# A change to a kernel

A Trainium2 kernel in raw Bass. Each change is traced through the code before it is run; then its result is given, and at the end why.

## The inputs

From the reference program:

~~~python
kernel_name = 'mk_decoder_preln_d1_seqx_r8_f31f26'
~~~

The reference program's inputs, by name, type and shape:

~~~text
x: float32 [16, 128, 128]
ctx_512: float32 [16, 128, 64]
L0_attn_A_log: float32 [128, 16]
L0_attn_D_param: float32 [128]
L0_attn_Wd: float32 [128, 128]
L0_attn_bd: float32 [128]
L0_attn_WB: float32 [128, 16]
L0_attn_bB: float32 [16]
L0_attn_WC: float32 [128, 16]
L0_attn_bC: float32 [16]
L0_attn_Wr: float32 [128, 4]
L0_attn_br: float32 [4]
L0_attn_up_w: float32 [4, 128, 512]
L0_attn_up_b: float32 [4, 512]
L0_attn_down_w: float32 [4, 512, 128]
L0_attn_down_b: float32 [4, 128]
L0_attn_ln_w: float32 [128]
L0_attn_ln_b: float32 [128]
L0_xattn_Wq: float32 [128, 128]
L0_xattn_bq: float32 [128]
L0_xattn_Wk: float32 [64, 128]
L0_xattn_bk: float32 [128]
L0_xattn_Wv: float32 [64, 128]
L0_xattn_bv: float32 [128]
L0_ffn_wg: float32 [128, 8]
L0_ffn_fc1_w: float32 [8, 512, 128]
L0_ffn_fc1_b: float32 [8, 512]
L0_ffn_fc2_w: float32 [8, 512, 128]
L0_ffn_fc2_b: float32 [8, 128]
L0_ffn_ln_gamma: float32 [128]
L0_ffn_ln_beta: float32 [128]
~~~

## The kernel

This version passes the check below. Parts that the changes do not touch are left out, as marked.

~~~python
from contextlib import ExitStack
import concourse.bass as bass
from concourse import mybir
ALU = mybir.AluOpType
ACT = mybir.ActivationFunctionType
AX = mybir.AxisListType
F32 = mybir.dt.float32
BF16 = mybir.dt.bfloat16
U32 = mybir.dt.uint32
I32 = mybir.dt.int32
P = 128
TILES = 16
GT = 4
PG = TILES // GT
GW = GT * P
SIZES = (4, 4, 4, 4)
G = len(SIZES)
START = [sum(SIZES[:g]) for g in range(G)]
TOKENS = TILES * P
NS = 16
UNITS = G * NS
CTXD = 64
E1 = 4
E2 = 8
FT = 4
HID = FT * P
# ... lines 27 to 35 left out
EQ = LATE0 // GW
QN = SLOTS // GW
ROW = P + 1
# ... lines 39 to 41 left out
CLIP_DB = 2.0
CLIP_H = 100.0
LOW = -3.0e38
# ... lines 45 to 50 stand in the diff
def downs(g, e):
    return 4 * START[g] + e * SIZES[g]
def pre_at(k, step):
    p, r = divmod(k - PRE0 - step, NS)
    return p if r == 0 and 0 <= p < PG else None
# ... lines 56 to 61 stand in the diff
    at_step = [slots[step] for slots in KV_SLOTS]
    return at_step.index(k) if k in at_step else None
# ... lines 64 to 75 stand in the diff
    return range(0, START[2]) if g == 1 else tiles_of(g)
def count_at(k, step):
    g = att_at(k, step)
# ... lines 79 to 85 stand in the diff
def firsts_at(k):
    found = []
    for g in range(1, G):
        first = next(s for s in range(NS * (G + 3)) if places_at(s) == g)
        for n, i in enumerate(counted(g)):
            if k == first + (n // 2 if g < G - 1 else 0):
                found.append((g, i))
# ... lines 93 to 100 stand in the diff
    with ExitStack() as st:
        def sb(name, shape, dt=F32):
            return st.enter_context(nc.sbuf_tensor(name, shape, dt))
        def sem(name):
            return st.enter_context(nc.semaphore(name))
# ... lines 106 to 111 left out
        yD = sb("yD", [P, TOKENS])
        acc = sb("acc", [P, TILES, P])
# ... lines 114 to 117 left out
        z0 = sb("z0", [P, GW])
# ... lines 119 to 122 left out
        am = sb("am", [P, GT, P])
        a = sb("a", [P, A_RING, GT, P])
        by_gate = a[:].rearrange("p k j n -> p (k j) n")
        h = sb("h", [P, H_RING, GW])
        hc = sb("hc", [P, HC_RING, GW])
        hid2 = sb("hid2", [P, 2, FT, CAP])
        hid = hid2[:, :, :, 0:GW]
        hid1 = hid2[:].rearrange("p a t n -> p (a t n)")[:, 0:E2 * FT * P].rearrange(
            "p (e t n) -> p e t n", e=E2, t=FT)
        w1 = sb("w1", [P, E1, HID])
        w2 = sb("w2", [P, E1, FT, P])
        fb_b = w1[:, 0:2, :].rearrange("p a (e d) -> p (a e) d", d=P)
        fc1T = sb("fc1T", [P, E2, HID])
        fc2 = sb("fc2", [P, E2, FT, P])
        fc1raw = hid2[:].rearrange("p a b c -> p (a b c)")[:, 0:E2 * HID].rearrange(
# ... lines 138 to 143 stand in the diff
        yslot = sb("yslot", [P, 2, GW])
        first_y = yD[:, :].rearrange("p (i d) -> p i d", d=P)
        second_y = xT[:, :].rearrange("p (i d) -> p i d", d=P)
        blank = yslot[:].rearrange("p b n -> p (b n)")[:, 0:GT * ROW].rearrange("p (j n) -> p j n", n=ROW)
        token = sb("token", [P, TILES], I32)
        pos = sb("pos", [P, 2, TILES])
        posu = sb("posu", [P, 2, TILES], U32)
# ... lines 151 to 170 left out
        ident = sb("ident", [P, P])
        ident_bf = sb("ident_bf", [P, P], BF16)
        tri = sb("tri", [P, P], BF16)
        ones_bf = sb("ones_bf", [P, P], BF16)
        selid = sb("selid", [3 * NROW, NROW], BF16)
        iota8 = sb("iota8", [P, 8])
        nhalf = sb("nhalf", [P, TILES])
        vecs = sb("vecs", [NVEC, P])
        cols = sb("cols", [P, NVEC])
# ... lines 180 to 205 left out
        ixf = sb("ixf", [P, 2, TILES, 8])
# ... lines 207 to 209 left out
        rz = sb("rz", [P, 2, TILES])
# ... lines 211 to 224 left out
        bank = [st.enter_context(nc.psum_tensor(f"bank{i}", [P, GW], F32)) for i in range(8)]
        C_BANK, MIX_BANK, DOWN_BANK, ATT_BANK = 1, 2, 5, 7
        PRE_BANK = MIX_BANK
# ... lines 228 to 233 stand in the diff
        dve_done = sem("dve_done")
        slow_done = sem("slow_done")
        const_done, pool_step = sem("const_done"), sem("pool_step")
# ... lines 237 to 257 left out
        gT_ps, gT_done, init_ps, init_done = sem("gT_ps"), sem("gT_done"), sem("init_ps"), sem("init_done")
        up_ps, hid_done, dn_ps = sem("up_ps"), sem("hid_done"), sem("dn_ps")
# ... lines 260 to 263 left out
        up1_ps, hid1_done, dn1_ps = sem("up1_ps"), sem("hid1_done"), sem("dn1_ps")
        ld_xe = [sem(f"ld_xe{k}") for k in range(2)]
        xeT_ps, xeT_done = sem("xeT_ps"), sem("xeT_done")
# ... lines 267 to 272 stand in the diff
        N_CONST = 13
        at = {}
        def quad(t, p):
            return t[:, p * GW:(p + 1) * GW]
        def quads(p):
            return slice(p * GT, (p + 1) * GT)
        def width(g):
            return SIZES[g] * P
        def grp(t, g):
            return t[:, START[g] * P:START[g] * P + width(g)]
        def gsl(g):
            return slice(START[g], START[g] + SIZES[g])
# ... lines 285 to 288 left out
        def count_bank(g):
            return ATT_BANK if g < G - 2 else C_BANK
        def drive_of(k):
            return bank[B_BANKS[k % 2]][:, 0:width(k // NS)]
        def state_of(k):
            return h[:, k % H_RING, 0:width(k // NS)]
        def decay_of(k):
# ... lines 296 to 301 stand in the diff
        def _(v):
            n = [0]
            def do(ins):
                ins.then_inc(dve_done, 1)
                n[0] += 1
                return n[0]
            def link(ins):
                v.wait_ge(dve_done, do(ins))
            def ln_stats(src, sl, g, k):
                for i in range(sl.start, sl.stop):
                    do(v.bn_stats(stats[:, i, :], src[:, i, :]))
# ... lines 313 to 388 left out
            def scan(k, clipped):
                v.wait_ge(dve_done, at["b", k])
                v.wait_ge(a_done, k + 1)
                if k >= H_RING:
                    v.wait_ge(dve_done, at["hc", k - H_RING])
# ... lines 394 to 401 left out
            def scan_clipped(k):
# ... lines 403 to 406 left out
                def step(ins):
# ... lines 408 to 456 left out
            def inverse_sum(g, k):
                sl = csl(g) if k else gsl(g)
                v.wait_ge(ex_done[k], g if k else g + 1)
                v.wait_ge(dve_done, at["ixf", k, g])
                link(v.tensor_reduce(zs[:, k, sl], ex[:, k, sl, 0:8], AX.X, ALU.add))
                link(v.reciprocal(rz[:, k, sl], zs[:, k, sl]))
            def gate_first(g):
                sl = gsl(g)
                inverse_sum(g, 0)
                link(one_hot(gate[:, sl, :], sl, 0, 0))
                do(v.tensor_tensor(gate[:, sl, :], gate[:, sl, :],
                                   rz[:, 0, sl].unsqueeze(2).to_broadcast([P, SIZES[g], 8]), ALU.mult))
                at["gate", g] = n[0]
            def add_expert(g, e):
                v.wait_ge(dn_ps, downs(g, e + 1))
                v.wait_ge(init_done, g + 1)
                v.wait_ge(dve_done, at["acc", g, e - 1] if e else at["gate", g])
                for j, i in enumerate(tiles_of(g)):
# ... lines 475 to 480 stand in the diff
                at["nmx", g] = n[0]
            def add_attention(g):
                v.wait_ge(p_done, g + 1)
                link(v.reciprocal(rps[:, gsl(g)], psums[:, gsl(g)]))
                v.wait_ge(o_ps, g + 1)
                v.wait_ge(biased[4], g + 1)
                for j, i in enumerate(tiles_of(g)):
                    do(v.scalar_tensor_tensor(x_tok[:, i, :], bank[ATT_BANK][:, j * P:(j + 1) * P],
                                              rps[:, i:i + 1], x_tok[:, i, :], ALU.mult, ALU.add))
# ... lines 490 to 500 left out
            def choices(g):
                sl = csl(g)
                v.wait_ge(dve_done, at["ixf", 1, g])
# ... lines 504 to 519 left out
            def places(g):
# ... lines 521 to 523 left out
                cum = bank[count_bank(g)][:, 0:2 * ng * 8].rearrange("p (r i e) -> p r i e", r=2, i=ng)
                tot = bank[count_bank(g)][:, 2 * ng * 8:4 * ng * 8].rearrange("p (r i e) -> p r i e", r=2, i=ng)
# ... lines 526 to 565 left out
            def early_seconds():
# ... lines 567 to 582 left out
                link(v.tensor_scalar(from_top[:], taken[:], -1.0, float(EARLY), ALU.mult, ALU.add))
                link(v.tensor_tensor(from_top[:], from_top[:], off[:, seen, 1, :], ALU.min))
                link(v.scalar_tensor_tensor(from_top[:], from_top[:], float(LATE - 1), home[:], ALU.add, ALU.add))
            def late_spots(g):
                sl = gsl(g)
                v.wait_ge(dve_done, n[0])
                for r, base in enumerate((from_low, from_top)):
                    do(v.tensor_tensor(ahead[:, sl, :] if r else loc[:, 0, sl, :], oh[:, r, sl, :],
                                       base[:].unsqueeze(1).to_broadcast([P, SIZES[g], 8]), ALU.mult))
                v.wait_ge(dve_done, n[0])
                for r, src in enumerate((loc[:, 0, sl, :], ahead[:, sl, :])):
                    do(v.tensor_reduce(spot[:, r, sl], src, AX.X, ALU.add))
# ... lines 595 to 601 stand in the diff
                    ln_stats(x_tok, quads(0), 0, 0)
                if k == PRE0 + 1:
                    decays()
# ... lines 605 to 611 left out
                if (g := pre_at(k, 12)) is not None:
                    bound_state(g)
                if (g := pre_at(k, 14)) is not None:
# ... lines 615 to 622 stand in the diff
                if (g := att_at(k, 2)) is not None:
                    add_normed(g)
                if (g := att_at(k, 3)) is not None:
                    ln_stats(x_tok, gsl(g), g, 2)
                if (g := att_at(k, 9)) is not None:
                    row_max(g)
                if (g := att_at(k, 13)) is not None:
                    add_attention(g)
                    ln_stats(x_tok, gsl(g), g, 3)
# ... lines 632 to 641 left out
                if k == SECONDS_SLOT:
# ... lines 643 to 645 left out
            def slot(k, clipped=False):
                if 0 <= k < UNITS:
                    scan(k, clipped)
                if 0 <= k + 1 < UNITS and k >= 0:
                    drive(k + 1)
                if 1 <= k <= UNITS:
                    read_out(k - 1)
                around(k)
# ... lines 654 to 659 stand in the diff
            drive(0)
            def units_of(p):
                return range(NS * p, NS * (p + 1) if p < PG - 1 else UNITS)
            def scan_groups(p):
                flag = v.value_load(flags[0:1, p:p + 1], min_val=0, max_val=1)
# ... lines 665 to 703 left out
            def take_out(t):
                e, j = t // LT, t % LT
                v.wait_ge(dn2_ps, t + 1)
                if j == 0:
                    v.wait_ge(y_sent[e % 2], 16 * GT * (e // 2 + 1))
                do(v.tensor_tensor(yslot[:, e % 2, j * P:(j + 1) * P], bank[4 + t % 2][:, 0:P],
                                   fb_b[:, e, :], ALU.add))
                at["yslot", t] = n[0]
# ... lines 712 to 717 left out
            v.wait_ge(acc_done, G)
            v.wait_ge(biased[3], G)
# ... lines 720 to 756 left out
        def _(sp):
            def load(dst, src, done):
                sp.dma_start(dst, src).then_inc(done, 16)
# ... lines 760 to 771 left out
            load(w2[:], down_w.rearrange("e (t p) d -> p e t d", p=P), ld_moe1)
            sp.wait_ge(const_done, N_CONST)
            load(bias1[0:E1, :], down_b, ld_moe1)
            load(wr_sb[:], Wr, ld_w2)
            load(br_b[:], everywhere(br, E1), ld_w2)
            load(wq_sb[:], Wq, ld_w2)
            load(wk_sb[:], Wk, ld_w2)
            load(wv_sb[:], Wv, ld_w2)
            load(wg_sb[:], wg, ld_w2)
            load(ctx_tok[:], ctx.rearrange("b t d -> t b d"), ld_ctx)
            load(fc2[:], fc2_w.rearrange("e (t p) d -> p e t d", p=P), ld_fc)
            for q in range(QN):
# ... lines 784 to 794 stand in the diff
                    sp.wait_ge(dve_done, at["dest", e - 2])
                low = LATE0 + e * LATE
                sp.dma_start(xe_tok[:, e % 2, :, :], slots_in[low:low + LATE, :].rearrange(
                    "(j p) d -> p j d", p=P)).then_inc(ld_xe[e % 2], 16)
            for k in range(2):
                sp.wait_ge(y_sent[k], 16 * GT * (QN // 2))
            for g in range(PG):
                for r, dst in enumerate((first_y, second_y)):
                    sp.dma_start(dst[:, quads(g), :], y_rows[r * TOKENS + g * GW:r * TOKENS + (g + 1) * GW, :]
                                 .rearrange("(j p) d -> p j d", p=P)).then_inc(ld_y[g], 16)
            for q in range(PG):
                sp.wait_ge(dve_done, at["out", q])
                sp.dma_start(out[quads(q)].rearrange("b t d -> t b d"), acc[:, quads(q), :]).then_inc(stored, 16)
            sp.wait_ge(stored, 16 * PG)
        @block.gpsimd
        def _(pool):
            made = [0]
            def step(ins):
# ... lines 813 to 851 left out
            def inverse_root(sl, g, k):
# ... lines 853 to 861 left out
                pool.tensor_tensor(nmr[:, sl], nmr[:, sl], rstd[:, sl], ALU.mult).then_inc(rstd_done[k], 1)
# ... lines 863 to 876 left out
                part(2, bcm).then_inc(parts_done, 1)
            def dispatch(r, i):
# ... lines 879 to 884 stand in the diff
                    pool.wait_ge(y_started, pre_of(g) + 1)
                else:
                    pool.wait_ge(summed, k)
                pool.wait_ge(dve_done, at["hc", k])
                pool.tensor_tensor(grp(yD, g), grp(yD, g), read_of(k), ALU.add).then_inc(summed, 1)
            for k in range(FIRST_SLOT, LAST_SLOT + 1):
                if 0 <= k - 1 < UNITS:
# ... lines 892 to 902 left out
                if (g := pre_at(k, 7)) is not None:
                    pool.wait_ge(sp_ln, g + 1)
                    pool.wait_ge(relu_done, g + 1)
                    pool.tensor_tensor(quad(delta, g), quad(delta, g), z1[:], ALU.add).then_inc(delta_done, 1)
                if (g := pre_at(k, 8)) is not None:
                    pool.wait_ge(delta_done, g + 1)
                    pool.wait_ge(xT_done[0], g + 1)
                    pool.tensor_tensor(quad(u, g), quad(delta, g), quad(xT, g), ALU.mult).then_inc(u_done, 1)
                if (g := pre_at(k, 11)) is not None:
                    pool.wait_ge(dve_done, at["boundmax", g])
                    pool.wait_ge(absx_done, g + 1)
                    pool.tensor_tensor(z2[:], z2[:], absx[:], ALU.mult).then_inc(w_done, 1)
                if (g := att_at(k, 0)) is not None:
                    inverse_root(gsl(g), g, 1)
                if (g := att_at(k, 3)) is not None:
                    inverse_root(gsl(g), g, 2)
                if (g := att_at(k, 5)) is not None:
                    pool.wait_ge(normed[2], g + 1)
                    add_bias(gsl(g), 4)
                if (g := att_at(k, 13)) is not None:
                    inverse_root(gsl(g), g, 3)
                if (g := att_at(k, 14)) is not None:
                    pool.wait_ge(normed[3], g + 1)
# ... lines 926 to 931 stand in the diff
                    if i == START[G - 1]:
                        pool.wait_ge(scattered, 16 * 2 * START[G - 1])
# ... lines 934 to 937 left out
                    if i == TILES - 1:
                        pool.wait_ge(dve_done, at["pos", 1, g])
                        for second_of in tiles_of(g):
                            dispatch(1, second_of)
                if k in SECONDS_PARTS:
# ... lines 943 to 945 left out
            def send(half, j, to):
                pool.indirect_dma_start(y_rows[:], bass.IndirectOffsetOnAxis(ap=to, axis=0),
                                        yslot[:, half, j * P:(j + 1) * P], None, bounds_check=2 * TOKENS - 1,
                                        oob_is_err=False).then_inc(y_sent[half], 16)
# ... lines 950 to 963 left out
        def _(act):
            def load(dst, src, done):
                act.dma_start(dst, src).then_inc(done, 16)
# ... lines 967 to 973 left out
            act.activation(cols[:], bank[ATT_BANK][:, 0:NVEC], ACT.Copy).then_inc(cols_done, 1)
            act.wait_ge(cols_done, 1)
            act.wait_ge(const_done, N_CONST)
            def turn(k, g, dst, b):
                act.wait_ge(xT_ps[k], g + 1)
                act.activation(dst, bank[b][:, 0:dst.shape[-1]], ACT.Copy).then_inc(xT_done[k], 1)
# ... lines 980 to 987 left out
            def normalize(k, g, sl, dst, src):
                act.wait_ge(rstd_done[k], min(g, 1) + 1 if k == 0 else g + 1)
                for i in range(sl.start, sl.stop):
                    ins = act.activation(dst[:, i, :], src[:, i, :], ACT.Identity, bias=nmr[:, i:i + 1],
                                         scale=rstd[:, i:i + 1])
                ins.then_inc(normed[k], 1)
            def exp_scores(g, k):
                sl = csl(g) if k else gsl(g)
                act.wait_ge(dve_done, at["dif", k, g])
                act.activation(ex[:, k, sl, :], dif[:, k, sl, :], ACT.Exp).then_inc(ex_done[k], 1)
            def silu(g, i):
                e, f = i // FT, i % FT
                m = g * E1 + e
                act.wait_ge(up_ps, m * FT + f + 1)
                if f == 0 and m >= 2:
# ... lines 1003 to 1008 stand in the diff
                if (g := att_at(k, 1)) is not None:
                    normalize(1, g, gsl(g), acc, acc)
                if (g := att_at(k, 4)) is not None:
                    normalize(2, g, gsl(g), xn, x_tok)
                if (g := att_at(k, 14)) is not None:
                    normalize(3, g, gsl(g), xn, x_tok)
                if (g := pre_at(k, 4)) is not None:
                    act.wait_ge(sp_exp, 2 * g + 1)
                    act.activation(z0[:], z0[:], ACT.Exp, scale=-1.0).then_inc(sp_exp, 1)
                if (g := mix_at(k, 3)) is not None:
# ... lines 1019 to 1025 left out
                if (g := att_at(k, 10)) is not None:
                    act.wait_ge(dve_done, at["nmx", g])
                    for j, i in enumerate(tiles_of(g)):
                        act.activation(xn[:, i, :], bank[ATT_BANK][:, j * P:(j + 1) * P], ACT.Exp,
                                       bias=nmx[:, i:i + 1], accum_out=psums[:, i:i + 1]
                                       ).then_inc(p_done if j == SIZES[g] - 1 else p_step, 1)
# ... lines 1032 to 1037 left out
                if (g := pre_at(k, 4)) is not None:
# ... lines 1039 to 1041 left out
                    act.activation(z1[:], z0[:], ACT.Ln, bias=1.0).then_inc(sp_ln, 1)
# ... lines 1043 to 1048 left out
                if (g := pre_at(k, 3)) is not None:
# ... lines 1050 to 1052 left out
                    act.activation(z0[:], bank[MIX_BANK][:], ACT.Abs,
                                   bias=cols[:, C_BD:C_BD + 1]).then_inc(sp_exp, 1)
                    act.activation(quad(delta, g), bank[MIX_BANK][:], ACT.Relu,
                                   bias=cols[:, C_BD:C_BD + 1]).then_inc(relu_done, 1)
                if (g := pre_at(k, 7)) is not None:
# ... lines 1058 to 1060 left out
                    act.activation(rows[:, g % 2, :], bank[PRE_BANK][0:3 * NROW, 0:GW // 2].bitcast(BF16),
                                   ACT.Copy).then_inc(rows_done, 1)
                if (g := pre_at(k, 6)) is not None:
                    act.wait_ge(sp_ln, g + 1)
                    act.activation(absx[:], quad(xT, g), ACT.Abs).then_inc(absx_done, 1)
# ... lines 1066 to 1071 stand in the diff
                if (g := mix_at(k, 8)) is not None:
                    act.wait_ge(init_ps, g + 1)
                    act.activation(acc[:, gsl(g), :], tiles3(bank[MIX_BANK][:, 0:width(g)]), ACT.Copy).then_inc(init_done, 1)
                if (g := kv_at(k, 0)) is not None:
                    act.wait_ge(ctxT_ps, g + 1)
                    act.activation(ctxT[:, 0:width(g)], bank[MIX_BANK][0:CTXD, 0:width(g)], ACT.Copy).then_inc(ctxT_done, 1)
                if (g := kv_at(k, 1)) is not None:
                    act.wait_ge(k_ps, g + 1)
                    if g == G - 1:
                        act.wait_ge(dve_done, at["bound", PG - 1])
                    act.activation(keys(g), bank[MIX_BANK][:, 0:width(g)], ACT.Identity,
                                   bias=cols[:, C_BK:C_BK + 1]).then_inc(k_done, 1)
                if (g := kv_at(k, 2)) is not None:
                    act.wait_ge(v_ps, g + 1)
                    act.activation(values(g), tiles3(bank[MIX_BANK][:, 0:width(g)]), ACT.Copy).then_inc(v_done, 1)
                if (g := att_at(k, 5)) is not None:
                    turn(1, g, grp(xT, g), ATT_BANK)
                if (g := att_at(k, 6)) is not None:
                    act.wait_ge(q_ps, g + 1)
                    act.activation(grp(yD, g), bank[ATT_BANK][:, 0:width(g)], ACT.Identity,
                                   bias=cols[:, C_BQ:C_BQ + 1]).then_inc(q_done, 1)
                if (g := att_at(k, 11)) is not None:
                    act.wait_ge(pT_ps, g + 1)
                    act.activation(grp(xT, g), bank[ATT_BANK][:, 0:width(g)], ACT.Copy).then_inc(pT_done, 1)
# ... lines 1096 to 1103 stand in the diff
                               ).then_inc(early_T, 1)
            for e in range(E2):
                for f in range(FT):
                    act.wait_ge(up1_ps, e + 1)
                    act.activation(hid1[:, e, f, :], bank[UP_BANKS[e % 2]][:, f * P:(f + 1) * P], ACT.Silu,
                                   bias=cols[:, C_FCB + e * FT + f:C_FCB + e * FT + f + 1]).then_inc(hid1_done, 1)
            def copy_expert(e):
                act.wait_ge(xeT_ps, e + 1)
                if e >= 2:
                    act.wait_ge(up2_ps, FT * (e - 1))
                act.activation(xeT[:, e % 2, :], bank[6 + e % 2][:], ACT.Copy).then_inc(xeT_done, 1)
# ... lines 1115 to 1121 left out
            for e in range(E2):
                for f in range(FT):
# ... lines 1124 to 1129 left out
                    act.activation(hid2[:, e % 2, f, 0:LATE], bank[m % 4][:],
                                   ACT.Silu, bias=cols[:, C_FCB + m:C_FCB + m + 1]).then_inc(hid2_done, 1)
# ... lines 1132 to 1142 left out
        def _(pe):
            pe.wait_ge(const_done, N_CONST)
            pe.wait_ge(ld_vec, 16 * N_VEC)
            pe.transpose(bank[ATT_BANK][:, 0:NVEC], vecs[:], ident[0:NVEC, 0:NVEC]).then_inc(cols_ps, 1)
            read = {MIX_BANK: None, C_BANK: (dve_done, at["hc", UNITS - 1]), ATT_BANK: (cols_done, 1)}
            def claim(b, reader):
                if read[b]:
                    pe.wait_ge(*read[b])
                read[b] = reader
                return bank[b]
# ... lines 1153 to 1162 left out
            def send_C(k):
                if k:
                    pe.wait_ge(dve_done, at["hc", k - 1])
                broadcast_row(C_BANK, NS + k % NS, k // NS, C_ps)
            def broadcast_row(b, row, g, done):
# ... lines 1168 to 1170 left out
                pe.matmul(bank[b][:, 0:width(g)], selid[:, row:row + 1].to_broadcast([3 * NROW, P]),
                          rows[:, p % 2, at_col:at_col + width(g)],
                          start=True, stop=True).then_inc(done, 1)
            def up(g, i):
                e, f = i // FT, i % FT
                m = (g * E1 + e) * FT + f
                if m >= 2:
                    pe.wait_ge(hid_done, m - 1)
                pe.matmul(bank[UP_BANKS[f % 2]][:, 0:width(g)], w1[:, e, f * P:(f + 1) * P], grp(yD, g),
                          start=True, stop=True).then_inc(up_ps, 1)
            def down(g, e, j):
                m = g * E1 + e
                pe.wait_ge(hid_done, (m + 1) * FT)
                if j == 0 and m:
                    pe.wait_ge(dve_done, at["acc", (m - 1) // E1, (m - 1) % E1])
                for f in range(FT):
# ... lines 1187 to 1192 stand in the diff
                if (g := pre_at(k, 3)) is not None:
                    o = claim(MIX_BANK, (relu_done, g + 1))
                    pe.wait_ge(ld_w, 16 * N_W)
                    pe.wait_ge(xT_done[0], g + 1)
                    pe.matmul(o[:], wd_sb[:], quad(xT, g), start=True, stop=True).then_inc(z_ps, 1)
                if (g := pre_at(k, 4)) is not None:
                    o = claim(PRE_BANK, (dve_done, at["bc", g]))
# ... lines 1200 to 1218 left out
                if (g := pre_at(k, 13)) is not None:
                    o = claim(PRE_BANK, (dve_done, at["worst", g]))
                    pe.wait_ge(dve_done, at["bound", g])
                    pe.transpose(o[0:1, 0:P], bound[:, g:g + 1], ident[:]).then_inc(worst_ps, 1)
                if 0 <= (e := k - FC_SLOT) < E2:
                    o = claim(ATT_BANK, (fcT_done, e + 1))
                    pe.wait_ge(ld_fc, 16 * N_FC)
                    for f in range(FT):
                        ins = pe.transpose(o[:, f * P:(f + 1) * P], fc1raw[:, e, f, :], ident[:])
                    ins.then_inc(fcT_ps, 1)
                if k >= 0:
                    around_attention(k)
# ... lines 1231 to 1237 stand in the diff
                        up(g, i)
            def around_mixture(k):
                if (g := mix_at(k, 0)) is not None:
                    o = claim(MIX_BANK, (dve_done, at["lg", 0, g]))
                    pe.wait_ge(ld_w2, 16 * N_W2)
                    for j in range(SIZES[g]):
                        i = START[g] + j
                        if j == 0:
                            pe.wait_ge(summed, NS * (g + 1))
# ... lines 1247 to 1252 stand in the diff
                    for j in range(SIZES[g]):
                        ins = pe.transpose(o[0:8, j * P:(j + 1) * P], gate[:, START[g] + j, :], ident[:])
                    ins.then_inc(gT_ps, 1)
                for half in range(2):
                    if (g := mix_at(k, 7 + half)) is None:
                        continue
                    o = bank[MIX_BANK] if half else claim(MIX_BANK, (init_done, g + 1))
                    if half == 0:
                        pe.wait_ge(gT_done, g + 1)
                    for j in range(half * SIZES[g] // 2, (half + 1) * SIZES[g] // 2):
                        i = START[g] + j
                        pe.matmul(o[:, j * P:(j + 1) * P], yD[:, i * P:(i + 1) * P], ident[:],
                                  start=True, stop=False)
                        ins = pe.matmul(o[:, j * P:(j + 1) * P], gT[:, j * P:(j + 1) * P], bias1[:],
                                        start=False, stop=True)
                    if half:
# ... lines 1269 to 1276 stand in the diff
                    if e % GT == 0:
                        pe.wait_ge(dve_done, at["h", UNITS - 2 + e // GT])
                    ins = pe.transpose(bank[B_BANKS[e // GT]][:, e % GT * P:(e % GT + 1) * P],
                                       xe_early[:, e, 0:P], ident[:])
                    if e % GT == GT - 1:
                        ins.then_inc(early_ps, 1)
            def around_attention(k):
                if (g := kv_at(k, 0)) is not None:
                    o = claim(MIX_BANK, (ctxT_done, g + 1))
                    pe.wait_ge(ld_ctx, 16)
                    for j in range(SIZES[g]):
                        ins = pe.transpose(o[0:CTXD, j * P:(j + 1) * P], ctx_tok[:, START[g] + j, :], ident[:])
# ... lines 1289 to 1342 left out
            for k in range(FIRST_SLOT, LAST_SLOT + 1):
# ... lines 1344 to 1352 left out
                if 0 <= k and k + 1 < UNITS:
                    send_C(k + 1)
            def early_down(e):
                pe.wait_ge(hid1_done, FT * (e + 1))
                if e == GT:
                    claim(MIX_BANK, None)
                for f in range(FT):
# ... lines 1360 to 1366 stand in the diff
                for f in range(FT):
                    if e >= 2 and f == 0:
                        pe.wait_ge(hid1_done, FT * (e - 1))
                    ins = pe.matmul(bank[UP_BANKS[e % 2]][:, f * P:(f + 1) * P], fc1T[:, e, f * P:(f + 1) * P],
# ... lines 1371 to 1375 left out
            def turn_expert(e):
                pe.wait_ge(ld_xe[e % 2], 16 * (e // 2 + 1))
                if e == 0:
                    pe.wait_ge(hid1_done, FT * E2)
# ... lines 1380 to 1398 left out
            def expert_down(e, tiles=range(LT)):
                pe.wait_ge(hid2_done, FT * (e + 1))
# ... lines 1401 to 1429 left out
            pe.wait_ge(acc_done, G)
# ... lines 1431 to 1458 left out
~~~

## The check

Each version is built for the chip and then run in the instruction-level simulator with its race detector on. The run must end, and the outputs must be finite and agree with the reference within bounds. A version can fail by a data race, a semaphore race, a deadlock, NaN or inf, wrong values, a read of memory that it has not written, or a refusal by the build. The simulator fills memory that was never written with NaN and refuses most reads of bytes that still belong to an earlier tile. The race detector takes semaphore waits and drains, with what follows from them, as order. Queue order serves between TensorE's matmuls and transposes, except in the row-tile case below; on another engine it does not order a compute instruction's write after an earlier compute instruction's read, whatever the distance. It also counts as data races, when nothing orders them, two engines on one PSUM bank and 32-partition quadrant, reads included; two matmuls from different row tiles of one tiling mode into one bank and quadrant; and two Pool instructions in which different Q7 cores both read or both write the same 16 partitions, the cores being counted from each operand's start partition. A wait on an engine's compute instruction covers its earlier compute instructions. Most reads of SBUF or PSUM bytes last written under another tensor's name are refused, padding included.

## Change 1, to the kernel above

~~~diff
--- before.py
+++ after.py
@@ -45,6 +45,10 @@
 C_UPB, C_FCB, C_BD, C_D, C_BQ, C_BK = 0, 16, 48, 49, 50, 51
 NVEC = 52
 A_RING, A_BATCH, HC_RING, H_RING = 8, 4, 3, 3
+DENSE = G - 1
+MT = GT + E1 - 1
+W_RING = E1
+FULL = GT
 PRE0 = -NS
 def tiles_of(g):
     return range(START[g], START[g] + SIZES[g])
@@ -56,6 +60,9 @@
 def mix_at(k, step):
     g, r = divmod(k - NS - 1 - step, NS)
     return g if r == 0 and 0 <= g < G else None
+def dense_at(k, step):
+    g = mix_at(k, step)
+    return g if g != DENSE else None
 KV_SLOTS = [[NS * (g + 1) + r for r in (11, 12, 14)] for g in range(G - 2)]
 KV_SLOTS += [[NS * (G - 1) + r for r in (3, 5, 6)], [NS * (G - 1) + r for r in (10, 14, 15)]]
 def kv_at(k, step):
@@ -64,12 +71,13 @@
 LATE_STEPS = {0: 0, 1: 0, 2: 1, 3: 1, 4: 2, 5: 3, 6: 4, 7: 5, 9: 6, 10: 6, 11: 7, 12: 8, 13: 9, 14: 10, 15: 11,
               16: 12, 17: 13, 18: 13, 19: 14, 20: 15, 21: 16, 22: 17}
 LATE_PLACES = 20
+LAST_LAG = 16
 def att_at(k, step):
     for g in range(G):
         at_step = step if g < G - 2 else LATE_STEPS[step]
         if step >= 21 and g == G - 2:
             at_step = LATE_PLACES + step - 21
-        if k == NS * (g + 1) + 22 + at_step:
+        if k == NS * (g + 1) + (22 if g < G - 1 else LAST_LAG) + at_step:
             return g
     return None
 def counted(g):
@@ -79,7 +87,7 @@
     return None if g == 0 else g
 FIRSTS_SLOT = NS * G + 22
 SECONDS_SLOT = FIRSTS_SLOT + 1
-SECONDS_PARTS = {SECONDS_SLOT + 1: range(0, 2), SECONDS_SLOT + 3: range(2, 10), FIRSTS_SLOT + 9: range(10, 12)}
+SECONDS_PARTS = {SECONDS_SLOT + 1: range(0, 2), NS * G + LAST_LAG + LATE_STEPS[14]: range(2, 12)}
 def places_at(k):
     return G - 2 if k == FIRSTS_SLOT else next(
         (g for g in range(1, G) if g != G - 2 and att_at(k, 21) == g), None)
@@ -93,8 +101,17 @@
     return found
 FC_SLOT = 7
 FIRST_SLOT = PRE0
-LAST_SLOT = NS * G + 22 + LATE_STEPS[22]
-EARLY_SLOT = NS * G + 22 + LATE_STEPS[20]
+LAST_SLOT = NS * G + LAST_LAG + LATE_STEPS[22]
+EARLY_SLOT = NS * G + LAST_LAG + LATE_STEPS[20]
+CHOOSE_SLOT, COUNT_SLOT, SORT_SLOT, ROWS_SLOT, TURN_SLOT, TILE_SLOT, BACK_SLOT, ADD_SLOT = 66, 67, 68, 69, 72, 73, 78, 79
+def ups_at(k):
+    return [j for j in range(2 * (k - TILE_SLOT), 2 * (k - TILE_SLOT) + 2) if 0 <= j < MT]
+def downs_at(k):
+    done = [j - 1 for j in ups_at(k) if j]
+    return done + [MT - 1] if MT - 1 in ups_at(k) else done
+def half_of(j):
+    return 0 if j < GT else 1
+HALVES = ((0, GT), (GT, MT))
 def decoder_layer(nc, x, ctx, A_log, D_param, Wd, bd, WB, bB, WC, bC, Wr, br, up_w, up_b, down_w,
                   down_b, ln_w, ln_b, Wq, bq, Wk, bk, Wv, bv, wg, fc1_w, fc1_b, fc2_w, fc2_b,
                   ln_gamma, ln_beta, out):
@@ -138,6 +155,29 @@
             "p (e t d) -> p e t d", e=E2, t=FT)
         xe_early = sb("xe_early", [P, E2, ROW])
         xe_tok = sb("xe_tok", [P, 2, LT, ROW])
+        xs_tok = xe_early[:].rearrange("p e n -> p (e n)")[:, 0:MT * P].rearrange("p (j d) -> p j d", d=P)
+        ys = xe_tok[:].rearrange("p b j n -> p (b j n)")[:, 0:MT * P].rearrange("p (j d) -> p j d", d=P)
+        xsT = h[:].rearrange("p r n -> p (r n)")[:, 0:MT * P].rearrange("p (j n) -> p j n", n=P)
+        yraw = z0[:].rearrange("p (j d) -> p j d", d=P)
+        back = am
+        srt_in = nc.dram_tensor("srt_in", [MT * P, P], F32)
+        srt_out = nc.dram_tensor("srt_out", [MT * P, P], F32)
+        oh1 = sb("oh1", [P, GT, E1])
+        oh1_bf = sb("oh1_bf", [P, GT, E1], BF16)
+        off1 = sb("off1", [P, GT, E1])
+        spos = sb("spos", [P, GT])
+        sposu = sb("sposu", [P, GT], U32)
+        count1 = sb("count1", [P, E1])
+        full = sb("full", [P, E1, FULL])
+        rows128 = sb("rows128", [P, FULL])
+        below = sb("below", [P, E1, E1])
+        tiles1 = sb("tiles1", [P, E1])
+        lead1 = sb("lead1", [P, E1])
+        whose = sb("whose", [P, MT, E1])
+        owner = sb("owner", [P, MT])
+        owner_no = sb("owner_no", [1, MT], I32)
+        bias_of = sb("bias_of", [P, MT, FT, E1])
+        up_bias = sb("up_bias", [P, MT, FT])
         xe_flat = w2[:].rearrange("p e t d -> p (e t d)")
         xeT = xe_flat[:, 0:2 * LATE].rearrange("p (b n) -> p b n", b=2)
         xeT_early = xe_flat[:, 2 * LATE:2 * LATE + LATE0]
@@ -228,6 +268,7 @@
         B_BANKS = (0, 3)
         UP_BANKS = (4, 6)
         EARLY_BANKS = (DOWN_BANK, MIX_BANK)
+        DOWN_BANKS = (DOWN_BANK, C_BANK)
         ld_x = [sem(f"ld_x{p}") for p in range(PG)]
         ld_vec, ld_w, ld_w2, ld_ctx = sem("ld_vec"), sem("ld_w"), sem("ld_w2"), sem("ld_ctx")
         ld_moe1, ld_fc, ld_fb, ld_affine = sem("ld_moe1"), sem("ld_fc"), sem("ld_fb"), sem("ld_affine")
@@ -267,6 +308,11 @@
         up2_ps, hid2_done, dn2_ps = sem("up2_ps"), sem("hid2_done"), sem("dn2_ps")
         y_sent = [sem(f"y_sent{k}") for k in range(2)]
         ld_y = [sem(f"ld_y{q}") for q in range(PG)]
+        yT_ps, yraw_done, cnt_ps, cleared = sem("yT_ps"), sem("yraw_done"), sem("cnt_ps"), sem("cleared")
+        sorted_in, ld_rows, xs_ps, xsT_done = sem("sorted_in"), sem("ld_rows"), sem("xs_ps"), sem("xsT_done")
+        evicted, st_rows, gathered = sem("evicted"), sem("st_rows"), sem("gathered")
+        up3_ps, hid3_done, dn3_ps = sem("up3_ps"), sem("hid3_done"), sem("dn3_ps")
+        ld_wt = [sem(f"ld_wt{r}") for r in range(W_RING)]
         diag_done, sum_ps, stored = sem("diag_done"), sem("sum_ps"), sem("stored")
         block = st.enter_context(nc.Block())
         N_W, N_W2, N_VEC, N_MOE1, N_FC, N_AFFINE = 6, 6, 6, 3, 2, 5
@@ -296,6 +342,8 @@
             return a[:, k % A_RING, 0:SIZES[k // NS], :]
         def read_of(k):
             return hc[:, k % HC_RING, 0:width(k // NS)]
+        def hid_of(j, f):
+            return hid[:, j % 2, f, j // 2 % 4 * P:(j // 2 % 4 + 1) * P]
         def tiles3(t):
             return t.rearrange("p (j n) -> p j n", n=P)
         @block.vector
@@ -475,6 +523,57 @@
                     do(v.scalar_tensor_tensor(acc[:, i, :], bank[DOWN_BANK][:, j * P:(j + 1) * P],
                                               gate[:, i, e:e + 1], acc[:, i, :], ALU.mult, ALU.add))
                 at["acc", g, e] = n[0]
+            def choose_expert():
+                g = DENSE
+                v.wait_ge(dve_done, at["ixf", 0, g])
+                link(v.tensor_tensor(oh1[:], ixf[:, 0, gsl(g), 0:1].to_broadcast([P, GT, E1]),
+                                     iota8[:, 0:E1].unsqueeze(1).to_broadcast([P, GT, E1]), ALU.is_equal))
+                do(v.tensor_copy(oh1_bf[:], oh1[:]))
+                at["oh1"] = n[0]
+            def sort_places():
+                v.wait_ge(cnt_ps, 1)
+                cum = bank[MIX_BANK][:, 0:GT * E1].rearrange("p (i e) -> p i e", e=E1)
+                tot = bank[MIX_BANK][:, GT * E1:2 * GT * E1].rearrange("p (i e) -> p i e", e=E1)
+                room = [P, E1, FULL]
+                link(v.tensor_reduce(count1[:], tot.rearrange("p i e -> p e i"), AX.X, ALU.add))
+                link(v.tensor_tensor(full[:], count1[:].unsqueeze(2).to_broadcast(room),
+                                     rows128[:].unsqueeze(1).to_broadcast(room), ALU.is_gt))
+                link(v.tensor_reduce(tiles1[:], full[:], AX.X, ALU.add))
+                link(v.tensor_tensor(full[:], below[:], tiles1[:].unsqueeze(1).to_broadcast(room), ALU.mult))
+                link(v.tensor_reduce(lead1[:], full[:], AX.X, ALU.add))
+                link(v.tensor_scalar(off1[:, 0, :], lead1[:], float(P), -1.0, ALU.mult, ALU.add))
+                for j in range(GT - 1):
+                    link(v.tensor_tensor(off1[:, j + 1, :], off1[:, j, :], tot[:, j, :], ALU.add))
+                link(v.tensor_tensor(off1[:], off1[:], cum, ALU.add))
+                at["cnt"] = n[0]
+                link(v.tensor_tensor(off1[:], off1[:], oh1[:], ALU.mult))
+                link(v.tensor_reduce(spos[:], off1[:], AX.X, ALU.add))
+                link(v.tensor_copy(sposu[:], spos[:]))
+                at["spos"] = n[0]
+            def sort_owners():
+                wide = [P, MT, E1]
+                link(v.tensor_tensor(lead1[:], lead1[:], tiles1[:], ALU.add))
+                link(v.tensor_tensor(whose[:], iota8[:, 0:MT].unsqueeze(2).to_broadcast(wide),
+                                     lead1[:].unsqueeze(1).to_broadcast(wide), ALU.is_ge))
+                link(v.tensor_reduce(owner[:], whose[:], AX.X, ALU.add))
+                link(v.tensor_scalar_min(owner[:], owner[:], float(E1 - 1)))
+                link(v.tensor_copy(owner_no[:], owner[0:1, :]))
+                at["owner"] = n[0]
+                link(v.tensor_tensor(whose[:], owner[:].unsqueeze(2).to_broadcast(wide),
+                                     iota8[:, 0:E1].unsqueeze(1).to_broadcast(wide), ALU.is_equal))
+                link(v.tensor_tensor(bias_of[:], whose[:].unsqueeze(2).to_broadcast([P, MT, FT, E1]),
+                                     cols[:, C_UPB:C_UPB + E1 * FT].rearrange("p (e f) -> p f e", f=FT)
+                                     .unsqueeze(1).to_broadcast([P, MT, FT, E1]), ALU.mult))
+                link(v.tensor_reduce(up_bias[:], bias_of[:], AX.X, ALU.add))
+                at["up_bias"] = n[0]
+            def add_rows():
+                g = DENSE
+                v.wait_ge(gathered, 16 * GT)
+                v.wait_ge(init_done, g + 1)
+                for j, i in enumerate(tiles_of(g)):
+                    do(v.scalar_tensor_tensor(acc[:, i, :], back[:, j, :], rz[:, 0, i:i + 1], acc[:, i, :],
+                                              ALU.mult, ALU.add))
+                at["acc", g, E1 - 1] = n[0]
             def row_max(g):
                 v.wait_ge(sc_ps, g + 1)
                 do(v.tensor_reduce(nmx[:, gsl(g)], tiles3(bank[ATT_BANK][:, 0:width(g)]), AX.X, ALU.max, negate=True))
@@ -595,7 +694,7 @@
                 v.wait_ge(dve_done, n[0])
             def around(k):
                 for e in range(E1):
-                    if (g := mix_at(k, 4 * e + 9)) is not None:
+                    if (g := dense_at(k, 4 * e + 9)) is not None:
                         add_expert(g, e)
                 if k == PRE0:
                     v.wait_ge(ld_x[0], 16)
@@ -615,8 +714,17 @@
                     decide(g)
                 if (g := mix_at(k, 1)) is not None:
                     route_first(g)
-                if (g := mix_at(k, 4)) is not None:
+                if (g := dense_at(k, 4)) is not None:
                     gate_first(g)
+                if k == CHOOSE_SLOT:
+                    choose_expert()
+                if k == SORT_SLOT:
+                    sort_places()
+                if k == ROWS_SLOT:
+                    sort_owners()
+                    gate_first(DENSE)
+                if k == ADD_SLOT:
+                    add_rows()
                 if (g := att_at(k, 0)) is not None:
                     v.wait_ge(dve_done, at["acc", g, E1 - 1])
                     ln_stats(acc, gsl(g), g, 1)
@@ -654,6 +762,9 @@
             link(v.memset(lg[:], LOW))
             link(v.memset(off[:, 0, :, :], 0.0))
             v.wait_ge(const_done, N_CONST)
+            link(v.tensor_scalar_mul(rows128[:], iota8[:, 0:FULL], float(P)))
+            link(v.tensor_tensor(below[:], iota8[:, 0:E1].unsqueeze(1).to_broadcast([P, E1, E1]),
+                                 iota8[:, 0:E1].unsqueeze(2).to_broadcast([P, E1, E1]), ALU.is_lt))
             link(v.tensor_scalar(home[:], iota8[:], float(LATE), float(LATE0), ALU.mult, ALU.add))
             for k in range(FIRST_SLOT, 0):
                 slot(k)
@@ -784,11 +895,36 @@
                 load(slots_in[q * GW:(q + 1) * GW, :].rearrange("(p r) d -> p r d", p=P), blank, zeroed)
             for q in range(2 * PG):
                 load(y_rows[q * GW:(q + 1) * GW, :].rearrange("(p r) d -> p r d", p=P), blank[:, :, 0:P], zeroed)
-            sp.wait_ge(up_ps, G * E1 * FT)
+            load(srt_in[0:GW, :].rearrange("(p r) d -> p r d", p=P), blank[:, :, 0:P], cleared)
+            load(srt_in[GW:MT * P, :].rearrange("(p r) d -> p r d", p=P), blank[:, 0:MT - GT, 0:P], cleared)
+            def weights(j):
+                r = j % W_RING
+                e = sp.value_load(owner_no[0:1, j:j + 1], min_val=0, max_val=E1 - 1)
+                if j >= W_RING:
+                    sp.wait_ge(dn3_ps, j - W_RING + 1)
+                load(w1[:, r, :], up_w[bass.ds(e, 1), :, :].rearrange("e d f -> d (e f)"), ld_wt[r])
+                load(w2[:, r, :, :], down_w[bass.ds(e, 1), :, :].rearrange("e (t p) d -> p (e t) d", p=P), ld_wt[r])
+            def rows_out(half):
+                lo, hi = HALVES[half]
+                sp.wait_ge(evicted, half + 1)
+                load(srt_out[lo * P:hi * P, :].rearrange("(j p) d -> p j d", p=P), ys[:, lo:hi, :], st_rows)
+            sp.wait_ge(dve_done, at["owner"])
+            sp.wait_ge(dn_ps, downs(DENSE - 1, E1))
+            for j in range(W_RING - 1):
+                weights(j)
+            sp.wait_ge(sorted_in, 16 * GT)
+            load(xs_tok, srt_in[:].rearrange("(j p) d -> p j d", p=P), ld_rows)
+            for j in range(W_RING - 1, MT):
+                weights(j)
+            for half in range(2):
+                rows_out(half)
+            sp.wait_ge(dn3_ps, MT)
             sp.dma_start(fb_b, fc2_b.rearrange("(o e) d -> o e d", o=1).broadcast_to([P, E2, P])).then_inc(ld_fb, 16)
             sp.wait_ge(scattered, 16 * 2 * START[G - 1])
+            sp.wait_ge(xs_ps, 1)
             sp.dma_start(xe_early[:], slots_in[0:LATE0, :].rearrange("(e p) d -> p e d", p=P)).then_inc(ld_early, 16)
             sp.wait_ge(scattered, 16 * 2 * TILES)
+            sp.wait_ge(st_rows, 32)
             for e in range(E2):
                 if e >= 2:
                     sp.wait_ge(xeT_ps, e - 1)
@@ -879,6 +1015,20 @@
                 pool.indirect_dma_start(slots_in[:], bass.IndirectOffsetOnAxis(ap=posu[:, r, i:i + 1], axis=0),
                                         xrow[:, i, :], None, bounds_check=SLOTS - 1,
                                         oob_is_err=False).then_inc(scattered, 16)
+            def sort_rows():
+                pool.wait_ge(cleared, 32)
+                pool.wait_ge(yraw_done, 1)
+                pool.wait_ge(dve_done, at["spos"])
+                for j in range(GT):
+                    pool.indirect_dma_start(srt_in[:], bass.IndirectOffsetOnAxis(ap=sposu[:, j:j + 1], axis=0),
+                                            yraw[:, j, :], None, bounds_check=MT * P - 1,
+                                            oob_is_err=False).then_inc(sorted_in, 16)
+            def rows_back():
+                pool.wait_ge(st_rows, 32)
+                for j in range(GT):
+                    pool.indirect_dma_start(back[:, j, :], None, srt_out[:],
+                                            bass.IndirectOffsetOnAxis(ap=sposu[:, j:j + 1], axis=0),
+                                            bounds_check=MT * P - 1, oob_is_err=False).then_inc(gathered, 16)
             def add_state(k):
                 g = k // NS
                 if k % NS == 0:
@@ -926,6 +1076,10 @@
                     pool.tensor_copy(acc[:, gsl(g), :], xn[:, gsl(g), :]).then_inc(acc_done, 1)
                     pool.wait_ge(biased[4], g + 1)
                     add_bias(gsl(g), 3)
+                if k == ROWS_SLOT:
+                    sort_rows()
+                if k == BACK_SLOT:
+                    rows_back()
                 for g, i in firsts_at(k):
                     if i == 0:
                         pool.wait_ge(zeroed, 16 * (QN + 2 * PG))
@@ -1003,6 +1157,20 @@
                     act.wait_ge(dn_ps, downs((m - 2) // E1, (m - 2) % E1 + 1))
                 act.activation(hid[:, m % 2, f, 0:width(g)], bank[UP_BANKS[f % 2]][:, 0:width(g)], ACT.Silu,
                                bias=cols[:, C_UPB + i:C_UPB + i + 1]).then_inc(hid_done, 1)
+            def silu3(j):
+                act.wait_ge(up3_ps, j + 1)
+                if j == 0:
+                    act.wait_ge(dve_done, at["up_bias"])
+                    act.wait_ge(dn_ps, downs(DENSE - 1, E1))
+                for f in range(FT):
+                    ins = act.activation(hid_of(j, f), bank[UP_BANKS[j % 2]][:, f * P:(f + 1) * P], ACT.Silu,
+                                         bias=up_bias[:, j, f:f + 1])
+                ins.then_inc(hid3_done, 1)
+            def take_out(half):
+                lo, hi = HALVES[half]
+                act.wait_ge(dn3_ps, hi)
+                act.activation(ys[:, lo:hi, :], tiles3(bank[DOWN_BANKS[half]][:, 0:(hi - lo) * P]), ACT.Copy
+                               ).then_inc(evicted, 1)
             for k in range(FIRST_SLOT, LAST_SLOT + 1):
                 if (g := pre_at(k, 1)) is not None:
                     normalize(0, g, quads(g), xn, x_tok)
@@ -1066,6 +1234,14 @@
                 if 0 <= (e := k - FC_SLOT) < E2:
                     act.wait_ge(fcT_ps, e + 1)
                     act.activation(fc1T[:, e, :], bank[ATT_BANK][:], ACT.Copy).then_inc(fcT_done, 1)
+                if k == CHOOSE_SLOT:
+                    act.wait_ge(yT_ps, 1)
+                    act.activation(yraw, tiles3(bank[DOWN_BANKS[1]][:]), ACT.Copy).then_inc(yraw_done, 1)
+                if k == TURN_SLOT:
+                    act.wait_ge(xs_ps, 1)
+                    for half, (lo, hi) in enumerate(HALVES):
+                        act.activation(xsT[:, lo:hi, :], tiles3(bank[B_BANKS[half]][:, 0:(hi - lo) * P]), ACT.Copy
+                                       ).then_inc(xsT_done, 1)
                 if (g := mix_at(k, 6)) is not None:
                     act.wait_ge(gT_ps, g + 1)
                     act.activation(gT[:, 0:width(g)], bank[MIX_BANK][0:8, 0:width(g)], ACT.Copy).then_inc(gT_done, 1)
@@ -1096,8 +1272,14 @@
                 if (g := att_at(k, 15)) is not None:
                     turn(2, g, grp(xT, g), ATT_BANK)
                 for i in range(E1 * FT):
-                    if (g := mix_at(k, i)) is not None:
+                    if (g := dense_at(k, i)) is not None:
                         silu(g, i)
+                for j in ups_at(k):
+                    silu3(j)
+                    if j - 1 == GT - 1:
+                        take_out(0)
+                    if j == MT - 1:
+                        take_out(1)
             for h2 in range(EQ):
                 act.wait_ge(early_ps, h2 + 1)
                 act.activation(xeT_early[:, h2 * GW:(h2 + 1) * GW], bank[B_BANKS[h2]][:], ACT.Copy
@@ -1187,6 +1369,28 @@
                     ins = pe.matmul(bank[DOWN_BANK][:, j * P:(j + 1) * P], hid[:, m % 2, f, j * P:(j + 1) * P],
                                     w2[:, e, f, :], start=(f == 0), stop=(f == FT - 1))
                 ins.then_inc(dn_ps, 1)
+            def up3(j):
+                pe.wait_ge(xsT_done, half_of(j) + 1)
+                pe.wait_ge(ld_wt[j % W_RING], 32 * (j // W_RING + 1))
+                if j >= 2:
+                    pe.wait_ge(hid3_done, j - 1)
+                else:
+                    pe.wait_ge(hid_done, DENSE * E1 * FT)
+                for f in range(FT):
+                    ins = pe.matmul(bank[UP_BANKS[j % 2]][:, f * P:(f + 1) * P], w1[:, j % W_RING, f * P:(f + 1) * P],
+                                    xsT[:, j, :], start=True, stop=True)
+                ins.then_inc(up3_ps, 1)
+            def down3(j):
+                b = DOWN_BANKS[half_of(j)]
+                o = bank[b][:, j % GT * P:(j % GT + 1) * P]
+                pe.wait_ge(hid3_done, j + 1)
+                if j == 0:
+                    pe.wait_ge(dve_done, at["acc", DENSE - 1, E1 - 1])
+                if j == GT:
+                    claim(b, (evicted, 2))
+                for f in range(FT):
+                    ins = pe.matmul(o, hid_of(j, f), w2[:, j % W_RING, f, :], start=(f == 0), stop=(f == FT - 1))
+                ins.then_inc(dn3_ps, 1)
             def around(k):
                 if (g := pre_at(k, 2)) is not None:
                     turn_xn(0, g, quads(g), PRE_BANK)
@@ -1231,7 +1435,7 @@
                     around_mixture(k)
             def next_up(k):
                 for i in range(E1 * FT):
-                    if (g := mix_at(k, i)) is not None:
+                    if (g := dense_at(k, i)) is not None:
                         if i == 0:
                             pe.wait_ge(ld_moe1, 16 * N_MOE1)
                             pe.wait_ge(summed, NS * (g + 1))
@@ -1247,6 +1451,24 @@
                         ins = pe.matmul(o[:, j * E1:(j + 1) * E1], yD[:, i * P:(i + 1) * P], wr_sb[:],
                                         start=True, stop=True)
                     ins.then_inc(lg_ps[0], 1)
+                if k == CHOOSE_SLOT:
+                    o = claim(DOWN_BANKS[1], (yraw_done, 1))
+                    for j, i in enumerate(tiles_of(DENSE)):
+                        ins = pe.transpose(o[:, j * P:(j + 1) * P], yD[:, i * P:(i + 1) * P], ident[:])
+                    ins.then_inc(yT_ps, 1)
+                if k == COUNT_SLOT:
+                    o = claim(MIX_BANK, (dve_done, at["cnt"]))
+                    pe.wait_ge(dve_done, at["oh1"])
+                    flat = oh1_bf[:].rearrange("p i e -> p (i e)")
+                    pe.matmul(o[:, 0:GT * E1], tri[:], flat, start=True, stop=True)
+                    pe.matmul(o[:, GT * E1:2 * GT * E1], ones_bf[:], flat, start=True, stop=True).then_inc(cnt_ps, 1)
+                if k == TURN_SLOT:
+                    pe.wait_ge(ld_rows, 16)
+                    pe.wait_ge(dve_done, at["hc", UNITS - 1])
+                    for j in range(MT):
+                        ins = pe.transpose(bank[B_BANKS[half_of(j)]][:, j % GT * P:(j % GT + 1) * P],
+                                           xs_tok[:, j, :], ident[:])
+                    ins.then_inc(xs_ps, 1)
                 if (g := mix_at(k, 6)) is not None:
                     o = claim(MIX_BANK, (gT_done, g + 1))
                     pe.wait_ge(dve_done, at["gate", g])
@@ -1269,8 +1491,13 @@
                         ins.then_inc(init_ps, 1)
                 for e in range(E1):
                     for j in range(GT):
-                        if (g := mix_at(k, 4 * e + 5 + j)) is not None and j < SIZES[g]:
+                        if (g := dense_at(k, 4 * e + 5 + j)) is not None and j < SIZES[g]:
                             down(g, e, j)
+                for j in ups_at(k):
+                    up3(j)
+                    for done in downs_at(k):
+                        if done == j - 1 or done == j == MT - 1:
+                            down3(done)
             def turn_early():
                 pe.wait_ge(ld_early, 16)
                 for e in range(E2):
@@ -1360,7 +1587,8 @@
                     ins = pe.matmul(bank[EARLY_BANKS[e // GT]][:, e % GT * P:(e % GT + 1) * P], hid1[:, e, f, :],
                                     fc2[:, e, f, :], start=(f == 0), stop=(f == FT - 1))
                 ins.then_inc(dn1_ps, 1)
-            pe.wait_ge(dve_done, at["acc", G - 1, E1 - 1])
+            pe.wait_ge(hid3_done, MT)
+            pe.wait_ge(evicted, 1)
             for e in range(E2):
                 if e % GT == 0:
                     pe.wait_ge(early_T, e // GT + 1)
~~~

### Trace

1. Hunks in order. Constants: DENSE=3, MT=7, W_RING=4, FULL=4. `dense_at` drops group 3. LAST_LAG=16 moves group 3's attention, LAST_SLOT to 97, EARLY_SLOT to 95. SECONDS_PARTS becomes {88: 0..1, 90: 2..11}. New slots are 66, 67, 68, 69, 72, 73, 78, 79. Views: `xs_tok` in `xe_early`, `ys` in `xe_tok`, `xsT` in `h`, `yraw` in `z0`, `back` = `am`; two DRAM tensors, 16 small tiles. DOWN_BANKS (5, 1); 18 semaphores. Vector: sorting, owners, `add_rows`. SP: clearing, weights by owner, sorted rows in and out. Pool: `sort_rows`, `rows_back`. ACT: `silu3`, `take_out`, copies. PE: `up3`, `down3`, transposes, counts, a new closing wait.

2. Shapes. Sum of ceil(c/128) over four experts and 512 tokens is at most 7 = MT. `xs_tok` and `ys` take 896 of 8*129 = 1032 words, `xsT` 896 of 1536, `yraw` 512 of 512. The tiles add about 1.1 KB; no sum can be formed. The views keep their tensor's name, so no cross-name read arises.

3. Sorting arithmetic. `below[a,b]` is b<a, so `lead1` holds the tiles of earlier experts. `full` compares counts with 0, 128, 256, 384, a ceiling. Is the offset right? `float(P), -1.0` plus `cum` needs an inclusive `tri`; its contents are left out. Owners: the count of experts with j >= lead+tiles, clamped to 3, is correct, and trailing tiles work on zero rows. Each dependent Vector step uses `link`, which waits on completion. `tot` or `cum` is the only PSUM input of its instruction.

4. Bias. `bias_of` is [P,7,4,4]: one partition dim and three free dims, strides (4,0,1) and (0,1,4). The reduce gives cols of the tile's owner. The order of `cols` before it follows from the ACT instructions Vector has waited on since. This is legal.

5. Counts at slot 67. PE claims MIX_BANK, whose previous reader is `at["lg", 0, 3]` of slot 65. `at["cnt"]` is set after the last PSUM read (`off1 + cum`). The claim at 71 waits for that. Vector slot 66 runs `route_first` before `choose_expert`, so `ixf` exists. It closes.

6. C_BANK at 66: the claim waits for `hc` 63, the last reader of the C rows. ACT copies it to `yraw` and increments `yraw_done`. `down3(4)` claims with that reader and leaves (evicted, 2). The group-2 count comes after slot 76, with att step at most 20 giving 85; its claim line is left out.

7. `z0` as `yraw`: the last Ln on `z0` is at about slot 36. ACT queue order would not order a write after that read, but `sp_ln` goes to Pool's delta, through the scan to `summed`, PE and `yT_ps`, which ACT waits for. Whether `keys` or `values` live in `z0` is left out.

8. Clear and scatter. Two loads raise `cleared` to 32 from `blank`; `pool.wait_ge(cleared, 32)` also protects the later overwrite of `yslot`, since Vector writes it after its wait on `gathered`. Scatters wait for `yraw_done` and `at["spos"]`, and SP reads `srt_in` at `sorted_in` 64, the full count of four. The Trainium skill's DMA page says only the full count means landed, and each wait here is the full count.

9. Does SP's order deadlock? SP waits for owner (Vector 69), then dn_ps 48 (= downs(2,4) = 32+16, last down at 69), loads weights 0..2, waits for `sorted_in` (Pool 69), loads rows, then weights 3..6. Weight 4 waits for dn3_ps 1. Of these loads `down3(0)` needs only weights 0 and 1 and the rows, since `up3(1)` comes before it on PE. No cycle.

10. Weight ring. Round 0 brings ld_wt[0] to 32, which `up3(0)` waits for; round 1 starts only after dn3_ps 1, and `up3(4)` waits for 64. Dn3 also covers `up3(0)`, earlier on PE. Old w1/w2 readers are covered by dn_ps 48. No two increments can meet one wait.

11. Slot 72. PE waits for `ld_rows` and `hc` 63, transposes seven tiles into banks 0 and 3. ACT writes `h` after `xs_ps`, so Vector's last reads of `h` are ordered before it. `up3(0)` waits for xsT_done 1 and `up3(4)` for 2, so `turn_early` cannot overwrite banks 0 and 3 too early.

12. Up/down trips. Slot 73: up 0, up 1, down 0; 74: up 2, down 1, up 3, down 2; 75: up 4, down 3, up 5, down 4; 76: up 6, down 5, down 6. Up 0 and 1 wait hid_done 48; up j>=2 waits hid3_done j-1, which frees its bank. `hid_of` gives (0,0),(1,0),(0,1),(1,1),(0,2),(1,2),(0,3): all distinct. ACT's first write waits for dn_ps 48. `down3(0)` waits `at["acc", 2, 3]`, so bank 5 is free. Accumulation groups in one bank run one after another, so a start clears no open group.

13. Can PE and ACT block each other in slot 73? ACT's `turn(1,2)` comes before `silu3(0)` and needs PE's attention transposes of that slot. PE calls `around_attention(k)` before `around_mixture(k)`, so it closes. ACT `take_out(0)` follows `silu3(4)` and waits dn3_ps 4; PE issues down 3 after up 4, without waiting on eviction.

14. Return. `evicted` 1 and 2 gate the two `rows_out`; st_rows 32 gates Pool at 78. All seven tiles of `srt_out` are written. `am` was last used for the decays, before `hc` 63, which precedes `xs_ps` and so `st_rows`; its lines are partly left out. `add_rows` waits gathered 64 and init_done 4, with `rz` linked at slot 69. The down bias comes with gT at 72 and 73. `at["acc", 3, 3]` exists for att 0 at slot 80.

15. Reuse. `xe_early` is reloaded after `xs_ps`; `xe_tok` after `st_rows` 32; `fb_b` over w1 after dn3_ps 7. The closing PE waits, hid3_done 7 and evicted 1, free banks 4, 6 and 5. xeT_early over w2 comes after `early_ps`, a later PE instruction than all downs.

16. Does LAST_LAG mix groups 2 and 3 in ATT_BANK? Group 2 uses it at 73 to 79 and 81 to 83; group 3 starts at 83, with claims between. Pool slot 80 does group 3's `inverse_root` before group 2's step 14; ACT normalizes in the same order. Seconds at 90 finish 12+12 scatters = 384 before tile 12 at 96 waits for 384. SP's wait for 384 precedes PE's slot 95. It closes.

17. Build. `up_w[bass.ds(e, 1)]` merges a size-1 dim; down's e and t strides merge exactly (4*16384 = 65536). `value_load` on SP reads `owner_no` after its tick. Nothing illegal is visible.

18. No fault was found. The riskiest new access is the reuse of `h`, closed by `pe.wait_ge(dve_done, at["hc", UNITS - 1])`. What remains open is `tri` being inclusive and hidden aliases of `z0` and `am`. The forecast is a pass.

Verdict before the run: it passes the check (chance of passing: 77 in 100).

### Result

The version passed the check. It also gave the right result on a Trainium2 chip.

## Why change 1 passed

A near version deadlocked:

~~~text
DeadlockException: Deadlock detected!
simulate(): machine quiescent with 19 timeline(s) still parked — deadlock:
  core 0 I-11719: parked on SemWait { wait: SyncWait { sync_type: semaphore, id: 188, ant_name: Some("cum_ps"), wait_mode: sem_ge_imm, wait_value: Some(1), wait_reg: None }, receive_overhead_ns: 7 }
  core 0 I-12896: parked on SemWait { wait: SyncWait { sync_type: semaphore, id: 112, ant_name: Some("dve_done"), wait_mode: sem_ge_imm, wait_value: Some(535), wait_reg: None }, receive_overhead_ns: 8 }
[cut]
~~~

From that version to this one:

~~~diff
--- before.py
+++ after.py
@@ -1470,9 +1470,4 @@
                                            xs_tok[:, j, :], ident[:])
                     ins.then_inc(xs_ps, 1)
-                for j in ups_at(k):
-                    up3(j)
-                    for done in downs_at(k):
-                        if done == j - 1 or done == j == MT - 1:
-                            down3(done)
                 if (g := mix_at(k, 6)) is not None:
                     o = claim(MIX_BANK, (gT_done, g + 1))
@@ -1499,4 +1494,9 @@
                         if (g := dense_at(k, 4 * e + 5 + j)) is not None and j < SIZES[g]:
                             down(g, e, j)
+                for j in ups_at(k):
+                    up3(j)
+                    for done in downs_at(k):
+                        if done == j - 1 or done == j == MT - 1:
+                            down3(done)
             def turn_early():
                 pe.wait_ge(ld_early, 16)
~~~

The tightest spot is slot 73, where PE and ACT wait on each other. There ACT meets `if (g := mix_at(k, 8))` for group 3 and runs `act.wait_ge(init_ps, g + 1)`, that is 4. `silu3(0)` and its `hid3_done` increment come later in the same loop body. PE supplies that `init_ps` count in the second half of its `mix_at(k, 7 + half)` block.

In the passing version `for j in ups_at(k):` stands after that block, so the increment is issued before `down3(0)` waits with `pe.wait_ge(hid3_done, j + 1)`.

The near version ran the loop before the block. PE then waited in `down3(0)` for `hid3_done` 1, while ACT waited for an `init_ps` that PE had still to issue. The code alone shows this cycle.

The printed part of the message names only `cum_ps` at 1 and `dve_done` at 535. The first is likely Vector waiting in a later slot for a count that the stuck PE never makes, so a consequence. The printed part does not show the pair itself.

The rule comes from the code: each engine's stream waits in its written order, so a wait must not precede the instruction that unblocks its producer.

The trace in hindsight. The forecast was right, but its reasons closed the riskiest place only in part. Step 13 asked the right question, whether PE and ACT block each other in slot 73. It tested `turn(1,2)` and `take_out(0)` and left out `act.wait_ge(init_ps, g + 1)`, which also precedes `silu3(0)`. Step 14 placed the bias work at 72 and 73 without tying it to that wait. Step 18 named the reuse of `h` as riskiest, while the near version broke on issue order.

The slots, the 48, 64 and 384 counts and the `hid_of` pairs recount correctly. Steps 3, 6, 7 and 14 rested partly on left-out lines. The pass settles the inclusive `tri`, and shows no harm from the `z0` and `am` aliases in that run.

To carry over. When new work with a PE to ACT to PE round trip is placed inside a per-slot schedule, list every wait that ACT meets earlier in that slot and check that PE issues each matching increment before its own wait on ACT.
